# A change to a kernel

A Trainium2 kernel in raw Bass. Each change is traced through the code before it is run; then its result is given, and at the end why.

## The inputs

The reference program's inputs, by name, type and shape:

~~~text
x: float32 [8, 256, 128]
ctx_1024: float32 [8, 64, 128]
mask_BxSxS2_bk0: bool [8, 256, 64]
L0_xattn_ln1_g: float32 [128]
L0_xattn_ln1_b: float32 [128]
L0_xattn_ln2_g: float32 [128]
L0_xattn_ln2_b: float32 [128]
L0_xattn_ln3_g: float32 [128]
L0_xattn_ln3_b: float32 [128]
L0_xattn_a1_wq: float32 [128, 128]
L0_xattn_a1_wk: float32 [128, 128]
L0_xattn_a1_wv: float32 [128, 128]
L0_xattn_a1_wo: float32 [128, 128]
L0_xattn_a1_bo: float32 [128]
L0_xattn_a2_wq: float32 [128, 128]
L0_xattn_a2_wk: float32 [128, 128]
L0_xattn_a2_wv: float32 [128, 128]
L0_xattn_a2_wo: float32 [128, 128]
L0_xattn_a2_bo: float32 [128]
L0_xattn_ff_w1: float32 [128, 1024]
L0_xattn_ff_b1: float32 [1024]
L0_xattn_ff_w2: float32 [512, 128]
L0_xattn_ff_b2: float32 [128]
L0_xattn_d_q1: float32 [1]
L0_xattn_d_k1: float32 [1]
L0_xattn_d_v1: float32 [1]
L0_xattn_d_w1: float32 [1]
L0_xattn_d_q2: float32 [1]
L0_xattn_d_k2: float32 [1]
L0_xattn_d_v2: float32 [1]
L0_xattn_d_w2: float32 [1]
L1_xattn_qn_w: float32 [128]
L1_xattn_qn_b: float32 [128]
L1_xattn_cn_w: float32 [128]
L1_xattn_cn_b: float32 [128]
L1_xattn_n2_w: float32 [128]
L1_xattn_n2_b: float32 [128]
L1_xattn_q_w: float32 [128, 128]
L1_xattn_kv_w: float32 [128, 256]
L1_xattn_proj_w: float32 [128, 128]
L1_xattn_proj_b: float32 [128]
L1_xattn_fc1_w: float32 [128, 512]
L1_xattn_fc1_b: float32 [512]
L1_xattn_fc2_w: float32 [512, 128]
L1_xattn_fc2_b: float32 [128]
L2_xattn_W_qkv: float32 [384, 128]
L2_xattn_b_qkv: float32 [384]
L2_xattn_W_o: float32 [128, 128]
L2_xattn_b_o: float32 [128]
L2_xattn_ln_gamma: float32 [128]
L2_xattn_ln_beta: float32 [128]
L3_xattn_sa_wq: float32 [128, 128]
L3_xattn_sa_bq: float32 [128]
L3_xattn_sa_wk: float32 [128, 128]
L3_xattn_sa_bk: float32 [128]
L3_xattn_sa_wv: float32 [128, 128]
L3_xattn_sa_bv: float32 [128]
L3_xattn_sa_wo: float32 [128, 128]
L3_xattn_sa_bo: float32 [128]
L3_xattn_ca_wq: float32 [128, 128]
L3_xattn_ca_bq: float32 [128]
L3_xattn_ca_wk: float32 [128, 128]
L3_xattn_ca_bk: float32 [128]
L3_xattn_ca_wv: float32 [128, 128]
L3_xattn_ca_bv: float32 [128]
L3_xattn_ca_wo: float32 [128, 128]
L3_xattn_ca_bo: float32 [128]
L3_xattn_ln1_g: float32 [128]
L3_xattn_ln1_b: float32 [128]
L3_xattn_ln2_g: float32 [128]
L3_xattn_ln2_b: float32 [128]
L3_xattn_ln3_g: float32 [128]
L3_xattn_ln3_b: float32 [128]
L3_xattn_router_w: float32 [128, 8]
L3_xattn_router_b: float32 [8]
L3_xattn_e_w1: float32 [8, 128, 512]
L3_xattn_e_b1: float32 [8, 512]
L3_xattn_e_w2: float32 [8, 512, 128]
L3_xattn_e_b2: float32 [8, 128]
~~~

## The kernel

This version passes the check below. Parts that the changes do not touch are left out, as marked.

~~~python
from collections import Counter
from contextlib import ExitStack
import numpy as np
import concourse.bass as bass
from concourse import mybir
F32 = mybir.dt.float32
BF16 = mybir.dt.bfloat16
F16 = mybir.dt.float16
U8 = mybir.dt.uint8
I8 = mybir.dt.int8
ALU = mybir.AluOpType
ACT = mybir.ActivationFunctionType
AX = mybir.AxisListType
P = 128
NBATCH = 8
SEQ = 256
CTX = 64
D = 128
# ... lines 19 to 21 left out
EXPERTS = 8
FF = 512
# ... lines 24 to 29 left out
UNIT = 1024
CHUNK = 512
NCHUNK = NBATCH * SEQ // CHUNK
class Attention:
    def __init__(self, name, over_self, causal=False, masked=False, norm="pre", bias=True):
        self.name, self.over_self, self.causal, self.masked = name, over_self, causal, masked
        self.norm, self.bias = norm, bias
        self.keys = SEQ if over_self else CTX
        self.last = 4
# ... lines 39 to 73 left out
    def rounds_before(self, p, t):
        if t < 0:
            p, t = p - 1, t + self.steps
        if isinstance(p, int):
# ... lines 78 to 80 left out
    def run_quant(self, eng, step):
        def emit(p):
            for t in range(self.steps):
                step(self, p, t)
# ... lines 85 to 92 stand in the diff
        with eng.Fori(self.lo, self.hi) as p:
            emit(p)
        for p in range(self.hi, self.last):
            emit(p)
    def run(self, eng, emit):
        for p in range(self.first, self.lo):
            emit(p)
        if self.hi - self.lo > 1:
            with eng.Fori(self.lo, self.hi) as p:
# ... lines 102 to 148 left out
    def __init__(self, name, gated=False, norm="pre", experts=1):
        self.name, self.gated, self.norm, self.experts = name, gated, norm, experts
        self.tiles = FF // P * experts
        self.chain = 24 if experts > 1 else 0
LAYERS = [
# ... lines 154 to 165 left out
STACKED = ["x1", "x2", "sa", "ca"]
# ... lines 167 to 173 left out
BIASED = 8
HI_BY_VECTOR = 1
STEPS = ["q1", "k1", "v1", "w1", "q2", "k2", "v2", "w2"]
def counts(layer):
    if isinstance(layer, FeedForward):
        n = NCHUNK * layer.tiles
        c = dict(bn=NBATCH, stats=NBATCH, eps_added=NBATCH, rstd=NBATCH, z=NBATCH, x_based=NBATCH,
                 chunk_turned=NCHUNK, chunk_hT=NCHUNK, up=n, act=n, down=n if layer.experts > 1 else NCHUNK,
                 taken=NCHUNK * layer.experts)
# ... lines 183 to 205 left out
    c.update(scored=banks, maxed=banks, max_hi=n, max_split=n, max_turned=n, max_landed=n, scored_t=banks,
             exped=banks, valued=NBATCH * layer.value_steps, den_ready=NBATCH, context_ready=NBATCH)
    if layer.over_self:
        c["keyed"] = 4 * NBATCH
    else:
        c.update(staged=NBATCH, staged_v=NBATCH, ctx_done=6, ctx_hi=4, ctx_part=4, ctx_keyed=4, ctx_free=6)
        if layer.masked:
            c["staged_m"] = NBATCH
    return c
TOTAL, BASE = Counter(), []
for _layer in LAYERS:
    BASE.append(Counter(TOTAL))
# ... lines 218 to 220 left out
def following(index):
    return (LAYERS[index + 1], BASE[index + 1]) if index + 1 < len(LAYERS) else None
A1, A2 = LAYERS[0], LAYERS[1]
# ... lines 224 to 229 stand in the diff
def live(index, count=NBATCH):
    return not isinstance(index, int) or 0 <= index < count
def wait(eng, sem, value):
    if not isinstance(value, int) or value > 0:
        eng.wait_ge(sem, value)
def wait_apart(eng, sem, value, order):
    eng.wait_ge(sem, value)
    if not isinstance(value, int):
        eng.sem_inc(order, 1)
def build(nc, ins, out):
    with ExitStack() as ctx:
# ... lines 241 to 275 left out
        ff0_up = sb("ff0_up", [P, 2 * FF])
        ff0_down = sb("ff0_down", [P, FF // P, D])
        ff1_up = sb("ff1_up", [P, FF])
        ff1_down = sb("ff1_down", [P, FF // P, D])
        moe_up = sb("moe_up", [P, EXPERTS, FF])
        moe_down = sb("moe_down", [P, EXPERTS, FF // P, D])
        ff_bias = sb("ff_bias", [P, 8 + 4 + 4 * EXPERTS])
# ... lines 283 to 294 left out
        hT = sb("hT", [P, 2, SEQ])
# ... lines 296 to 329 left out
        act_g = sb("act_g", [P, 2, CHUNK])
        U = sb("U", [P, 2, CHUNK])
# ... lines 332 to 338 left out
        SC = [bank("scores0", UNIT), bank("scores1", UNIT)]
        TP = [bank("turned0"), bank("turned1")]
        CO = bank("context")
        RD = bank("rounds")
        S = {n: ctx.enter_context(nc.semaphore("s_" + n)) for n in SEMAPHORES}
# ... lines 344 to 400 left out
        def _(sp):
# ... lines 402 to 405 left out
            with sp.Fori(0, NBATCH // 2) as i:
                for u in range(2):
                    b = 2 * i + u
                    sp.wait_ge(fin["done"], b + 1)
# ... lines 410 to 412 left out
        def _(pe):
            def quant_scores(L, B, p, t):
# ... lines 415 to 417 left out
                wait(pe, S["exped"], B["exped"] + n - 1)
                if u == 0:
                    wait(pe, S["round_free"], B["round_free"] + L.rounds_before(p, t))
# ... lines 421 to 436 left out
            def quant_turn(L, B, p, t):
# ... lines 438 to 443 left out
                wait(pe, S["landed"], B["landed"] + n - 1)
# ... lines 445 to 448 left out
            def quant_values(L, B, p, t):
# ... lines 450 to 453 left out
                wait(pe, S["landed"], B["landed"] + n + 1)
# ... lines 455 to 467 left out
            def query_scores(L, B, p, t, k):
# ... lines 469 to 471 left out
                if u % 2 == 0 and k == 0:
                    wait(pe, S["round_free"], B["round_free"] + L.rounds_before(p, t - 2))
# ... lines 474 to 482 left out
                if not L.over_self:
                    for i in range(2):
                        last = pe.matmul(dst[:, 256 * i:256 * i + 256], QS[:, b, u, P * i:P * i + P],
                                         K_IN[:, b, 256 * u:256 * u + 256], start=(i == 0), stop=not L.masked,
                                         skip_group_check=True)
# ... lines 488 to 491 left out
                else:
# ... lines 493 to 495 left out
                    pe.matmul(view, QS[:, b, u, P * i:P * i + P], keys[:, heads, 0:kn], start=True, stop=False,
                              skip_group_check=True)
                    last = pe.matmul(view[:, :, kn - P:kn], ident_b[:, :],
                                     causal_b[:, 0, None, :].to_broadcast([P, 512 // kn, P]), start=False, stop=True,
                                     skip_group_check=True)
# ... lines 501 to 513 left out
            def key_scores(L, B, p, t, k):
# ... lines 515 to 522 left out
                wait(pe, S["exped"], B["exped"] + m - 1)
                if not L.over_self:
                    for h in range(2):
                        c = 256 * u + P * h
                        pe.matmul(dst[:, 256 * h:256 * h + 256], K_IN[:, b, c:c + P], q, start=(h == 0), stop=False,
                                  skip_group_check=True)
                    if L.masked:
                        pe.matmul(dst.rearrange("p (h q) -> p h q", h=2), ident_b[:, :],
                                  maskT_in[:, b, None, :].to_broadcast([P, 2, SEQ]), start=False, stop=False,
                                  skip_group_check=True)
# ... lines 533 to 535 left out
                else:
                    kt, heads, qn = (0, range(2 * k, 2 * k + 2), SEQ) if k < 2 else (1, range(4), P)
                    view = dst.rearrange("p (g q) -> p g q", q=qn)
                    for i, g in enumerate(heads):
                        c = UNIT * u + SEQ * g + P * kt
                        pe.matmul(view[:, i, :], KBD[:, b, c:c + P], q[:, SEQ - qn:SEQ], start=(i == 0), stop=False,
                                  skip_group_check=True)
                    pe.matmul(view[:, :, 0:P], ident_b[:, :],
                              causal_b[:, 1, None, :].to_broadcast([P, 512 // qn, P]), start=False, stop=False,
                              skip_group_check=True)
# ... lines 546 to 549 left out
            def values(L, B, p, t, kt):
                def products(value, ones, src, at, width, start, stop):
                    for g in range(4):
                        pe.matmul(CO[32 * g:32 * g + 32, at:at + width], value(g), src(g), start=start, stop=stop,
                                  skip_group_check=True)
# ... lines 555 to 558 left out
                if L.over_self:
# ... lines 560 to 562 left out
                    if kt == 0:
                        wait(pe, S["exped"], B["exped"] + L.banks * (n + 1))
# ... lines 565 to 579 left out
                if j == 0:
                    wait(pe, S["exped"], B["exped"] + QUADS * (batch + 1))
# ... lines 582 to 597 left out
            def round_of(L, B, p, t, j):
# ... lines 599 to 603 left out
                wait(pe, S["round_free"], B["round_free"] + at[0] - (0 if L.quant or after_hT else 1))
                bank = RDS[L.quant][at[3]]
                items = [x for x in L.rounds[t % L.per_batch][j] if live(L.batch(p, t, x[0][0]))]
                for kind, c in items:
# ... lines 608 to 619 left out
                    elif kind == "V" and L.over_self:
                        for i in range(2):
                            last = pe.matmul(dst[:, P * i:P * i + P], hT[:, b, P * i:P * i + P], w(L.name + "_v"),
# ... lines 623 to 626 left out
                    elif kind[0] == "Q" or L.over_self:
                        weight = by_unit[:, "QK".index(kind[0]), :] if L.name == "a1" else \
                            w(f"{L.name}_{kind[0].lower()}") if L.quant else stacked[:, STACKED.index(L.name), "QK".index(kind[0]), int(kind[1]), :]
                        last = pe.matmul(dst, weight, hT[:, b, :], start=True, stop=True)
                    else:
                        last = pe.matmul(dst[:, 0:CTX], w(L.name + "_k"), ctxT[:, batch, 0, :], start=True, stop=True)
# ... lines 633 to 639 stand in the diff
                    round_of(L, B, p, t, 0)
                quant_turn(L, B, p, t)
                quant_values(L, B, p, t)
                if n_rounds > 1:
                    round_of(L, B, p, t, 1)
            def attention(L, B):
# ... lines 646 to 648 left out
                for s in BANK_READERS:
                    wait(pe, S[s], B[s])
                def float_body(p):
                    for t in range(L.steps):
# ... lines 653 to 662 left out
                        else:
                            if isinstance(p, int) and (p, t) == L.context_step:
# ... lines 665 to 672 left out
            def chunk_turn(L, B, c):
                wait(pe, S["z"], B["z"] + 2 * c + 2)
                wait(pe, S["chunk_hT"], B["chunk_hT"] + c)
# ... lines 676 to 718 stand in the diff
            def experts(L, B):
                for s in BANK_READERS:
                    wait(pe, S[s], B[s])
                pe.wait_ge(weights_split, 6 * EXPERTS)
                banks = (*SQ, *SK)
                def up(c, k):
                    n, e, at = L.tiles * c + k, k // 4, P * (k % 4)
                    dst = banks[k % 4]
                    if k == 0:
                        wait(pe, S["chunk_hT"], B["chunk_hT"] + c + 1)
                    wait(pe, S["act"], B["act"] + n - 3)
                    hi, lo = up_parts[:, e, at:at + P], up_parts[:, e, FF + at:FF + at + P]
                    pe.matmul(dst, hi, h_parts[:, 0, :], start=True, stop=False)
                    pe.matmul(dst, hi, h_parts[:, 1, :], start=False, stop=False)
                    pe.matmul(dst, lo, h_parts[:, 0, :], start=False, stop=True).then_inc(S["up"], 1)
                def down(c, k):
                    n, e, first, final_ = L.tiles * c + k, k // 4, k % 4 == 0, k % 4 == 3
                    wait(pe, S["split"], B["split"] + n + 1)
                    if first:
                        wait(pe, S["taken"], B["taken"] + EXPERTS * c + e - 1)
                    at = D * (k % 4)
                    hi, lo = down_parts[:, e, at:at + D], down_parts[:, e, FF + at:FF + at + D]
                    for i in range(4):
                        dst = TP[e % 2][:, P * i:P * i + P]
                        u_hi, u_lo = (U_parts[:, k % 4, part, P * i:P * i + P] for part in range(2))
                        pe.matmul(dst, u_hi, hi, start=(first and i == 0), stop=False, skip_group_check=True)
                        pe.matmul(dst, u_hi, lo, start=False, stop=False, skip_group_check=True)
                        last = pe.matmul(dst, u_lo, hi, start=False, stop=final_, skip_group_check=True)
                    last.then_inc(S["down"], 1)
# ... lines 748 to 766 left out
                def chunk(c, following):
                    for k in range(L.tiles):
                        up(c, k)
                        if k == 16:
                            turn_combine(c)
                        if k == 22:
                            expert_bias(c)
                        if k == 26 and following:
                            chunk_turn(L, B, c + 1)
                        if k == 30 and following:
                            router(c + 1)
                        if k > 1:
                            down(c, k - 2)
                    down(c, L.tiles - 2)
                    down(c, L.tiles - 1)
                chunk_turn(L, B, 0)
                router(0)
                chunk(0, True)
                with pe.Fori(1, NCHUNK - 1) as c:
                    chunk(c, True)
                chunk(NCHUNK - 1, False)
            pe.wait_ge(loaded["a"], N_LOADS["a"])
            pe.wait_ge(setup_v, V_SETUP)
            pe.wait_ge(regrouped, 1)
# ... lines 791 to 797 stand in the diff
                    for k in range(4):
                        last = pe.transpose(CO[:, P * k:P * k + P], ctx_rows[:, k, :], ident[:, :])
                    last.then_inc(setup_t, 1)
# ... lines 801 to 804 left out
                (attention if isinstance(L, Attention) else experts if L.experts > 1 else feed_forward)(L, BASE[i])
        @block.scalar
        def _(act):
            def hi(L, B, p, t, j):
# ... lines 809 to 817 left out
                for kind, c in items:
                    which, quad, layer = "QK".index(kind[0]), int(kind[1]), STACKED.index(L.name)
                    pick = k_lo if which else q_lo
                    bias = stack_bias_lo[:, layer, which, quad:quad + 1] if L.bias else 0.0
# ... lines 822 to 824 left out
            def quant_exps(L, B, p, t):
# ... lines 826 to 832 left out
                for h in range(L.heads if L.over_self else BIASED):
                    head = slice(L.keys * h, L.keys * h + L.keys)
                    last = act.activation(E[:, ring, head], SC[t % 2][:, head], ACT.Exp,
                                          bias=neg_max[:, ring, h:h + 1], scale=scale,
# ... lines 837 to 841 left out
                last.then_inc(S["exped"], 1)
# ... lines 843 to 850 left out
            def exps(L, B, p, t, banks):
# ... lines 852 to 854 left out
                for k in banks:
# ... lines 856 to 864 left out
                    act.activation(dst, SK[(L.banks * (t - 2) + k) % 2], ACT.Exp).then_inc(S["exped"], 1)
# ... lines 866 to 883 left out
            def context_hi(L, B):
                for i, src in enumerate((*SQ, *SK)):
# ... lines 886 to 888 left out
                    bias = stack_bias_lo[:, STACKED.index(L.name), 1, i:i + 1] if L.bias else 0.0
                    act.activation(hi_part[:, i % 2, :], src, ACT.Identity, bias=bias, scale=k_lo)\
                       .then_inc(S["ctx_hi"], 1)
            def round_off(L, B, p, t):
# ... lines 893 to 897 left out
                act.activation(E16[:, ring, :], E[:, ring, :], ACT.Copy, bias=HALF).then_inc(S["rounded"], 1)
# ... lines 899 to 907 left out
            def cross_casts(L, B, p, t):
                at = L.round(p, t, 0)
                batch, b = L.batch(p, t, "Q"), L.batch(0, t, "Q") % 2
                if live(batch):
                    act.wait_ge(S["round_free"], B["round_free"] + at[0] + 1)
# ... lines 913 to 915 left out
                if live(batch):
                    act.wait_ge(S["round_free"], B["round_free"] + at[0] + 1)
# ... lines 918 to 921 left out
                        half = VC16[rows_, b, 0, DH * i:DH * i + DH]
                        dst = bass.AP(half.tensor, half.offset, [half.ap[0], [64, 4], [48, 2], [1, DH]])
                        last = act.activation(dst, src[rows_, :, :, i, :], ACT.Copy)
# ... lines 925 to 930 stand in the diff
                if not L.over_self and t % L.per_batch == 0:
                    cross_casts(L, B, p, t)
            def attention(L, B):
# ... lines 934 to 936 left out
                def float_body(p):
                    for t in range(L.steps):
# ... lines 939 to 946 left out
                        else:
                            if isinstance(p, int) and (p, t) == L.context_step:
# ... lines 949 to 953 left out
                            land_max(L, B, p, t)
                            stage(L, B, p, t)
                wait(act, S["round_free"], B["round_free"])
# ... lines 957 to 975 stand in the diff
                banks = (*SQ, *SK)
                for s in ("scored_t", "valued"):
                    act.wait_ge(S[s], B[s])
                def chunk(c):
                    for k in range(L.tiles):
                        n = L.tiles * c + k
                        act.wait_ge(S["up"], B["up"] + n + 1)
                        wait(act, S["down"], B["down"] + n - 3)
                        bias = ff_bias[:, 12 + k:13 + k]
                        last = act.activation(U_full[:, k % 4, :], banks[k % 4], ACT.Gelu, bias=bias,
                                              scale=1 / WEIGHT_SCALE)
                        if k % 4 != HI_BY_VECTOR:
                            last = act.activation(U_parts[:, k % 4, 0, :], banks[k % 4], ACT.Gelu, bias=bias,
                                                  scale=1 / WEIGHT_SCALE)
                        last.then_inc(S["act"], 1)
                chunk(0)
                with act.Fori(1, NCHUNK) as c:
# ... lines 993 to 999 stand in the diff
                (attention if isinstance(L, Attention) else experts if L.experts > 1 else feed_forward)(L, BASE[i])
        @block.vector
        def _(dve):
# ... lines 1003 to 1026 left out
            def quant_maxima(L, B, p, t):
# ... lines 1028 to 1034 left out
                biased, layer = (L.heads, 0) if L.over_self else (BIASED, 1)
                dve.tensor_scalar(neg_max[:, ring, 0:biased], neg_raw[:, ring, 0:biased],
                                  neg_scale[:, layer:layer + 1], None, ALU.mult).then_inc(S["maxed"], 1)
# ... lines 1038 to 1059 left out
            def invert_sums(L, B, p, t):
# ... lines 1061 to 1063 left out
                dve.wait_ge(S["exped"], B["exped"] + n + 2)
                sums = row_sum[:, ring, 0:L.heads]
                if not L.over_self:
                    dve.tensor_reduce(row_sum[:, ring, BIASED:], E[:, ring, CTX * BIASED:].rearrange(
                        "p r (h k) -> p r h k", k=CTX), AX.X, ALU.add).then_inc(S["row_summed"], 1)
# ... lines 1069 to 1083 left out
            def quant_land(L, B, p, t):
# ... lines 1085 to 1090 left out
                dve.tensor_scalar(PT16[:, ring, :], TP[t % 2][:, :].bitcast(F16), HALF + QMAX, -HALF, ALU.min,
                                  ALU.add).then_inc(S["landed"], 1)
            def round_of(L, B, p, t, j):
# ... lines 1094 to 1099 left out
                done = [0]
                def part(ins):
                    done[0] += 1
                    ins.then_inc(S["part"], 1)
                    dve.wait_ge(S["part"], B["part"] + m + done[0])
# ... lines 1105 to 1107 left out
                if L.quant and items[0][0] == "Q0":
                    int_items(L, B, bank, items, p, t, h, m).then_inc(S["round_free"], 1)
# ... lines 1110 to 1130 left out
                last.then_inc(S["round_free"], 1)
# ... lines 1132 to 1146 left out
            def stack_item(L, B, bank, kind, batch, c, b, h, part):
                which, quad, layer = "QK".index(kind[0]), int(kind[1]), STACKED.index(L.name)
# ... lines 1149 to 1163 left out
            def value_item(L, bank, c0, b, h, part):
# ... lines 1165 to 1173 left out
                bias = row(L.name + "_v").rearrange("p (g c) -> p g c", g=4) if L.bias else None
# ... lines 1175 to 1193 left out
            def context_keys(L, B):
                layer = STACKED.index(L.name)
# ... lines 1196 to 1212 left out
            def context_values(L, B):
                halves = [slice(0, CTX), slice(CTX, 2 * CTX)]
                bias = row(L.name + "_v").rearrange("p (g c) -> p g c", g=4) if L.bias else None
                dve.wait_ge(values_cleared, 1)
                for half, bank in enumerate((TP[0], CO)):
                    dve.wait_ge(S["ctx_done"], B["ctx_done"] + 5 + half)
                    for x in range(4):
                        dst = VCTX[:, 4 * half + x, :, :].rearrange("p (g j) c -> p g j c", g=4)
                        src = bank[:, P * x:P * x + P].rearrange("p (g c) -> p g c", g=4)
                        for i in range(4):
                            rows_, c = halves[i % 2], slice(DH * i, DH * i + DH)
                            if L.bias:
                                last = dve.tensor_tensor(dst[rows_, :, i // 2, c], src[rows_, :, c], bias[rows_, :, c],
                                                         ALU.add)
# ... lines 1227 to 1233 stand in the diff
                NB = B
                if isinstance(batch, int) and NBATCH <= batch < NBATCH + 2:
                    normed, NB, batch = True, BASE[i + 1], batch - NBATCH
                if L.name == "a1" and isinstance(p, int) and (p, t) == (0, 0):
# ... lines 1238 to 1248 left out
            def attention(L, B, after):
# ... lines 1250 to 1252 left out
                wait(dve, S["round_free"], B["round_free"])
                wait(dve, S["taken"], B["taken"])
# ... lines 1255 to 1257 left out
                def head(p, t):
                    if isinstance(p, int) and p == L.last and t == 0:
                        dve.wait_ge(S["round_free"], B["round_free"] + L.rounds_before(p, -2))
                        head_norms(*after)
                def float_body(p):
                    for t in range(L.steps):
# ... lines 1264 to 1274 left out
                        else:
                            round_of(L, B, p, t - 1, 1)
                            if isinstance(p, int) and (p, t) == L.context_step:
                                context_keys(L, B)
                            if isinstance(p, int) and (p, t) == (0, 0):
# ... lines 1280 to 1284 left out
                            norm_apply(B, batch, b, plain=L.norm == "none")
                L.run(dve, float_body)
            def chunk_hT(L, B, c):
# ... lines 1288 to 1293 stand in the diff
                def take(c):
                    dve.wait_ge(S["down"], B["down"] + c + 1)
# ... lines 1296 to 1311 stand in the diff
                            head_norms(*after)
                        if following and k == 0:
# ... lines 1314 to 1326 stand in the diff
                return X[:, batches, :, :].rearrange("p b t d -> p (b t d)")
            def next_stats(B, c):
                for b in range(2):
                    norm_stats(B, 2 * c + 2 + b, b)
            def next_norms(B, c):
                for b in range(2):
                    wait(dve, S["x_based"], B["x_based"] + 2 * c + 1 + b)
                    norm_apply(B, 2 * c + 2 + b, b)
            def final_stats(c):
                wait(dve, S["taken"], BASE[-1]["taken"] + EXPERTS * (c + 1))
# ... lines 1337 to 1342 left out
            def experts(L, B):
# ... lines 1344 to 1350 left out
                def token_parts(c):
                    wait(dve, S["up"], B["up"] + L.tiles * c)
# ... lines 1353 to 1355 left out
                    dve.tensor_tensor(h_parts[:, 1, :], h, h_parts[:, 0, :], ALU.subtract).then_inc(S["chunk_hT"], 1)
                def split(c, k):
# ... lines 1358 to 1360 left out
                    if k % 4 == HI_BY_VECTOR:
                        dve.tensor_copy(hi, u).then_inc(S["u_hi"], 1)
                        dve.wait_ge(S["u_hi"], B["u_hi"] + L.tiles // 4 * c + k // 4 + 1)
                    dve.tensor_tensor(lo, u, hi, ALU.subtract).then_inc(S["split"], 1)
                def take(c, e):
                    dve.wait_ge(S["down"], B["down"] + L.tiles * c + 4 * e + 4)
                    if e == 0:
                        dve.wait_ge(S["x_based"], B["x_based"] + 2 * c + 2)
                    wait(dve, S["taken"], B["taken"] + EXPERTS * c + e)
# ... lines 1370 to 1374 left out
                    last.then_inc(S["taken"], 1)
                def add_bias(c):
                    dve.wait_ge(S["logits"], 3 * c + 3)
                    wait(dve, S["taken"], B["taken"] + EXPERTS * c + 6)
                    x = chunk_of_x(c)
                    dve.tensor_tensor(x, CO[:, :], x, ALU.add).then_inc(S["routed"], 1)
                    dve.wait_ge(S["routed"], 3 * c + 3)
                def chunk(c, following):
                    ended = not isinstance(c, int) or c > 0
                    for k in range(L.tiles):
                        if k == 28 and following:
                            tokens(c + 1)
                        if k == L.tiles - 1 and following:
                            token_parts(c + 1)
                        split(c, k)
                        if k == 8 and following:
                            next_stats(B, c)
                        if k == 12 and following:
                            next_norms(B, c)
                        if k == 30 and following:
                            routing(c + 1, 0)
                        if k in (2, 3, 4, 5):
                            routing(c, k - 1)
                        if k == 7:
                            routing(c, 5)
                        if k == 16 and ended:
                            final_stats(c - 1)
                        if k == 20 and ended:
                            final_norms(c - 1)
                        if k == 18:
                            dve.wait_ge(S["logits"], 3 * c + 2)
                            dve.tensor_copy(combineT[:, :], CO[0:EXPERTS, :]).then_inc(S["routed"], 1)
                        if k % 4 == 3 and k > 3:
                            take(c, k // 4 - 1)
                        if k == 27:
                            add_bias(c)
                    take(c, EXPERTS - 1)
                def routing(c, part):
                    done = [(0, EXP1, 7, 11, 14, EXP2)[part]]
                    def link(ins):
                        done[0] += 1
                        ins.then_inc(S["chain"], 1)
                        dve.wait_ge(S["chain"], L.chain * c + done[0])
# ... lines 1418 to 1450 left out
                    if part == 5:
# ... lines 1452 to 1457 left out
                        TT(combine[:, :, :], v(10), v(11), ALU.add).then_inc(S["routed"], 1)
# ... lines 1459 to 1497 left out
            def setup_float(part):
# ... lines 1499 to 1537 left out
                if part == 3:
                    dve.wait_ge(setup_t, 1)
                    for i in range(2):
                        last = dve.tensor_scalar(ctxN[:, :, i, :], CO[:, :].rearrange("p (b k) -> p b k", b=NBATCH),
                                                 col("cn_g"), col("cn_b"), ALU.mult, ALU.add)
                    link(last)
# ... lines 1544 to 1550 stand in the diff
                    dve.wait_ge(float_p, P_FLOAT)
                    dve.wait_ge(loaded["rows"], N_LOADS["rows"])
                if L.name == "moe":
                    dve.wait_ge(loaded["moe"], N_LOADS["moe"])
                if L.name == "moe":
                    experts(L, BASE[i])
                else:
                    (attention if isinstance(L, Attention) else feed_forward)(L, BASE[i], following(i))
        @block.gpsimd
        def _(pool):
            def inverse_std(B, batch, b, stats="stats", eps="eps_added", sems=S):
                wait_apart(pool, sems[stats], B[stats] + batch + 1, pool_order)
                pool.tensor_scalar(veps[:, b, :], mv[:, b, :, 1], EPS, None, ALU.add).then_inc(sems[eps], 1)
# ... lines 1564 to 1624 left out
            def quad_keys(L, B, p, t):
# ... lines 1626 to 1632 left out
                for i, (kind, c) in enumerate(L.rounds[t % L.per_batch][j]):
                    wait_apart(pool, S["part"], B["part"] + at[1] + i + 1, pool_order)
                    for g in range(2, 4):
                        slot = SEQ * (4 * int(kind[1]) + g)
                        last = pool.tensor_scalar(KBD[:, b, slot:slot + SEQ], KS[:, at[3], c:c + SEQ],
                                                  in_quad[:, g:g + 1], 0.0, ALU.mult, ALU.add)
                    last.then_inc(S["keyed"], 1)
            def head_norms(L, B):
                for b in range(2):
                    if L.norm == "none":
                        pool.sem_inc(S["rstd"], 1)
                    else:
                        inverse_std(B, b, b)
# ... lines 1646 to 1651 stand in the diff
                NL, NB = L, B
                if isinstance(batch, int) and NBATCH <= batch < NBATCH + 2:
                    normed, NL, NB, batch = True, LAYERS[i + 1], BASE[i + 1], batch - NBATCH
# ... lines 1655 to 1685 left out
            def setup_float():
                pool.wait_ge(float_v, 2)
                pool.tensor_scalar(ctx_veps[:, :], ctx_mv[:, :, 1], EPS, None, ALU.add).then_inc(float_p, 1)
# ... lines 1689 to 1699 left out
                pool.wait_ge(S["valued"], BASE[2]["valued"])
                pool.memset(VCTX[:, :, :, :], 0.0).then_inc(values_cleared, 1)
            def finish(i):
                for u in range(2):
                    inverse_std(Counter(), 2 * i + u, u, "stats", "eps", fin)
                for u in range(2):
# ... lines 1706 to 1712 left out
                    pool.tensor_tensor(final[:, u, :, :], final[:, u, :, :],
                                       row("out_b")[:, None, :].to_broadcast([P, 2, D]), ALU.add).then_inc(fin["done"], 1)
            def chunk_norms(L, B, c):
                for b in range(2):
                    inverse_std(B, 2 * c + b, b)
                for b in range(2):
# ... lines 1719 to 1726 stand in the diff
                if i == 0:
                    pool.wait_ge(loaded["moe"], N_LOADS["moe"])
                    pool.wait_ge(S["gated"], TOTAL["gated"])
                parts, scaled = (up_parts, down_parts)[i % 2][:, i // 2, :], act_g[:, i % 2, :]
                pool.tensor_scalar(scaled, parts.bitcast(F32), WEIGHT_SCALE, 0.0, ALU.mult, ALU.add)\
                    .then_inc(weights_split, 1)
                pool.wait_ge(weights_split, 3 * i + 1)
                pool.tensor_scalar(parts[:, 0:FF], scaled, 1.0, 0.0, ALU.mult, ALU.add).then_inc(weights_split, 1)
                pool.wait_ge(weights_split, 3 * i + 2)
                pool.tensor_tensor(parts[:, FF:2 * FF], scaled, parts[:, 0:FF], ALU.subtract).then_inc(weights_split, 1)
# ... lines 1737 to 1749 left out
            def regroup():
# ... lines 1751 to 1755 left out
                pool.tensor_tensor(in_half[:, :], picks[:, 22:30], picks[:, 30:38], ALU.add).then_inc(regrouped, 1)
# ... lines 1757 to 1835 left out
~~~

## The check

Each version is built for the chip and then run in the instruction-level simulator with its race detector on. The run must end, and the outputs must be finite and agree with the reference within bounds. A version can fail by a data race, a semaphore race, a deadlock, NaN or inf, wrong values, a read of memory that it has not written, or a refusal by the build. The simulator fills memory that was never written with NaN and refuses most reads of bytes that still belong to an earlier tile. The race detector takes semaphore waits and drains, with what follows from them, as order. Queue order serves between TensorE's matmuls and transposes, except in the row-tile case below; on another engine it does not order a compute instruction's write after an earlier compute instruction's read, whatever the distance. It also counts as data races, when nothing orders them, two engines on one PSUM bank and 32-partition quadrant, reads included; two matmuls from different row tiles of one tiling mode into one bank and quadrant; and two Pool instructions in which different Q7 cores both read or both write the same 16 partitions, the cores being counted from each operand's start partition. A wait on an engine's compute instruction covers its earlier compute instructions. Most reads of SBUF or PSUM bytes last written under another tensor's name are refused, padding included.

## Change 1, to the kernel above

~~~diff
--- before.py
+++ after.py
@@ -85,8 +85,10 @@
         if not self.over_self:
             for layer, p, t in JOINED:
                 step(layer, p, t)
-            for p in range(1, self.last + 1):
+            for p in range(1, 4):
                 emit(p)
+            for layer, x, t in TAIL:
+                step(layer, x, t)
             return
         for p in range(self.first, self.lo):
             emit(p)
@@ -224,6 +226,10 @@
 JOINED = [(A1, A1.last, 0), (A2, -1, 1), (A1, A1.last, 1), (A2, -1, 2), (A1, A1.last, 2), (A2, -1, 3)]
 JOINED += [x for t in range(4) for x in ((A1, A1.last, 3 + t), (A2, 0, t))]
 LAST_ROUND = (A1.last, 6)
+F0 = LAYERS[2]
+TAIL = [(A2, 4, 0), (A2, 4, 1), (F0, 0, None), (A2, 4, 2), (F0, 0, 0), (A2, 4, 3), (F0, 0, 1), (A2, 5, 0), (F0, 0, 2),
+        (A2, 5, 1), (F0, 0, 3)]
+TURN_BEFORE = (4, 3)
 A2.early = sum(key[:2] < (0, 3) for key in A2.table)
 A1.late = (A1.table[(*LAST_ROUND, 0)][0], A2.early)
 assert A1.late[0] == A1.total[0] - 1
@@ -633,7 +639,21 @@
                 last.then_inc(S["round_done"], 1)
             BANK_READERS = ("exped", "maxed", "subbed", "landed", "max_landed", "context_out", "round_free", "act",
                             "gated", "taken", "chunk_hT", "routed")
+            def early_chunk(L, c, k):
+                B = BASE[LAYERS.index(L)]
+                if k is None:
+                    pe.wait_ge(S["round_free"], B["round_free"] - 2)
+                    chunk_turn(L, B, c)
+                    return
+                up(L, B, c, k)
+                if k > 0:
+                    down(L, B, c, k - 1)
             def quant_step(L, p, t):
+                if L is F0:
+                    early_chunk(L, p, t)
+                    return
+                if L is A2 and isinstance(p, int) and (p, t) == TURN_BEFORE:
+                    pe.wait_ge(S["chunk_hT"], 1)
                 B, n_rounds = BASE[LAYERS.index(L)], len(L.rounds[t % L.per_batch])
                 quant_scores(L, B, p, t)
                 if n_rounds > 0:
@@ -676,43 +696,52 @@
                 for i in range(4):
                     last = pe.transpose(RD[:, P * i:P * i + P], z[:, i // 2, i % 2, :], ident[:, :])
                 last.then_inc(S["chunk_turned"], 1)
+            def up(L, B, c, k):
+                n = L.tiles * c + k
+                dst, h = SC[k % 2], hT[:, :, :].rearrange("p a k -> p (a k)")
+                if k == 0:
+                    wait(pe, S["chunk_hT"], B["chunk_hT"] + c + 1)
+                wait(pe, S["act"], B["act"] + n - 1)
+                if L.gated:
+                    wait(pe, S["gated"], B["gated"] + n - 1)
+                    if isinstance(c, int) and (c, k) in ((0, 0), (0, 1)):
+                        pe.wait_ge(S["exped"], B["exped"] + k - 1)
+                    pe.matmul(dst[:, 512:1024], ff0_up[:, FF + P * k:FF + P * k + P], h, start=True, stop=True)
+                    last = pe.matmul(dst[:, 0:512], ff0_up[:, P * k:P * k + P], h, start=True, stop=True)
+                else:
+                    last = pe.matmul(dst[:, 0:512], ff1_up[:, P * k:P * k + P], h, start=True, stop=True)
+                last.then_inc(S["up"], 1)
+            def down(L, B, c, k):
+                done, weight = ("gated", ff0_down) if L.gated else ("act", ff1_down)
+                wait(pe, S[done], B[done] + L.tiles * c + k + 1)
+                if k == 0:
+                    wait(pe, S["taken"], B["taken"] + c)
+                    if L.gated and isinstance(c, int) and c == 0:
+                        pe.wait_ge(S["landed"], B["landed"] - 1)
+                for i in range(4):
+                    last = pe.matmul(TP[0][:, P * i:P * i + P], U[:, k % 2, P * i:P * i + P], weight[:, k, :],
+                                     start=(k == 0 and i == 0), stop=(k == L.tiles - 1), skip_group_check=True)
+                if k == L.tiles - 1:
+                    last.then_inc(S["down"], 1)
             def feed_forward(L, B):
-                for s in BANK_READERS:
-                    wait(pe, S[s], B[s])
-                n_tiles = L.tiles
-                def up(c, k):
-                    n = n_tiles * c + k
-                    dst, h = SC[k % 2], hT[:, :, :].rearrange("p a k -> p (a k)")
-                    if k == 0:
-                        wait(pe, S["chunk_hT"], B["chunk_hT"] + c + 1)
-                    wait(pe, S["act"], B["act"] + n - 1)
-                    if L.gated:
-                        wait(pe, S["gated"], B["gated"] + n - 1)
-                        pe.matmul(dst[:, 512:1024], ff0_up[:, FF + P * k:FF + P * k + P], h, start=True, stop=True)
-                        last = pe.matmul(dst[:, 0:512], ff0_up[:, P * k:P * k + P], h, start=True, stop=True)
-                    else:
-                        last = pe.matmul(dst[:, 0:512], ff1_up[:, P * k:P * k + P], h, start=True, stop=True)
-                    last.then_inc(S["up"], 1)
-                def down(c, k):
-                    done, weight = ("gated", ff0_down) if L.gated else ("act", ff1_down)
-                    wait(pe, S[done], B[done] + n_tiles * c + k + 1)
-                    if k == 0:
-                        wait(pe, S["taken"], B["taken"] + c)
-                    for i in range(4):
-                        last = pe.matmul(TP[0][:, P * i:P * i + P], U[:, k % 2, P * i:P * i + P], weight[:, k, :],
-                                         start=(k == 0 and i == 0), stop=(k == n_tiles - 1), skip_group_check=True)
-                    if k == n_tiles - 1:
-                        last.then_inc(S["down"], 1)
                 def chunk(c, following):
-                    for k in range(n_tiles):
-                        up(c, k)
+                    for k in range(L.tiles):
+                        up(L, B, c, k)
                         if k > 0:
-                            down(c, k - 1)
+                            down(L, B, c, k - 1)
+                    end(c, following)
+                def end(c, following):
                     if following:
                         chunk_turn(L, B, c + 1)
-                    down(c, n_tiles - 1)
-                chunk_turn(L, B, 0)
-                chunk(0, True)
+                    down(L, B, c, L.tiles - 1)
+                for s in BANK_READERS:
+                    if not (L.gated and s == "chunk_hT"):
+                        wait(pe, S[s], B[s])
+                if L.gated:
+                    end(0, True)
+                else:
+                    chunk_turn(L, B, 0)
+                    chunk(0, True)
                 with pe.Fori(1, NCHUNK - 1) as c:
                     chunk(c, True)
                 chunk(NCHUNK - 1, False)
@@ -791,7 +820,6 @@
             for i, L in enumerate(LAYERS):
                 if L.name == "a2":
                     pe.wait_ge(loaded["b"], N_LOADS["b"])
-                if L.name == "f0":
                     pe.wait_ge(loaded["ff"], N_LOADS["ff"])
                 if L.name == "x1":
                     pe.wait_ge(float_v, V_FLOAT - 1)
@@ -925,6 +953,10 @@
                     last.then_inc(S["v_cast"], 1)
             def quant_step(L, p, t):
                 B = BASE[LAYERS.index(L)]
+                if L is F0:
+                    if t is not None:
+                        activate(L, B, p, t)
+                    return
                 quant_take_context(L, B, p, t)
                 quant_exps(L, B, p, t)
                 round_off(L, B, p, t)
@@ -957,19 +989,22 @@
                 wait(act, S["turned"], B["turned"])
                 wait(act, S["rounded"], B["rounded"])
                 L.run(act, float_body)
+            def activate(L, B, c, k):
+                n = L.tiles * c + k
+                act.wait_ge(S["up"], B["up"] + n + 1)
+                if L.gated:
+                    wait(act, S["gated"], B["gated"] + n - 1)
+                    act.activation(act_g[:, k % 2, :], SC[k % 2][:, 512:1024], ACT.Gelu,
+                                   bias=ff_bias[:, 4 + k:5 + k]).then_inc(S["act"], 1)
+                    return
+                act.activation(U[:, k % 2, :], SC[k % 2][:, 0:512], ACT.Gelu, bias=ff_bias[:, 8 + k:9 + k])\
+                   .then_inc(S["act"], 1)
             def feed_forward(L, B):
                 def chunk(c):
                     for k in range(L.tiles):
-                        n = L.tiles * c + k
-                        act.wait_ge(S["up"], B["up"] + n + 1)
-                        if L.gated:
-                            wait(act, S["gated"], B["gated"] + n - 1)
-                            act.activation(act_g[:, k % 2, :], SC[k % 2][:, 512:1024], ACT.Gelu,
-                                           bias=ff_bias[:, 4 + k:5 + k]).then_inc(S["act"], 1)
-                            continue
-                        act.activation(U[:, k % 2, :], SC[k % 2][:, 0:512], ACT.Gelu, bias=ff_bias[:, 8 + k:9 + k])\
-                           .then_inc(S["act"], 1)
-                chunk(0)
+                        activate(L, B, c, k)
+                if not L.gated:
+                    chunk(0)
                 with act.Fori(1, NCHUNK) as c:
                     chunk(c)
             def experts(L, B):
@@ -993,7 +1028,7 @@
                     chunk(c)
             act.wait_ge(setup_v, V_SETUP)
             for i, L in enumerate(LAYERS):
-                if L.name == "f0":
+                if L.name == "a2":
                     act.wait_ge(loaded["ff"], N_LOADS["ff"])
                 if L.name == "x1":
                     act.wait_ge(float_v, V_FLOAT)
@@ -1227,7 +1262,20 @@
                             else:
                                 last = dve.tensor_copy(dst[rows_, :, i // 2, c], src[rows_, :, c])
                     last.then_inc(S["ctx_free"], 1)
+            def early_chunk(L, c, k):
+                B = BASE[LAYERS.index(L)]
+                if k is None:
+                    chunk_hT(L, B, c)
+                    return
+                gate(L, B, c, k)
+                if k == 0:
+                    next_stats(B, c)
+                if k == 2:
+                    next_norms(B, c)
             def quant_step(L, p, t):
+                if L is F0:
+                    early_chunk(L, p, t)
+                    return
                 i, o = LAYERS.index(L), t % L.per_batch
                 B, batch, b = BASE[i], L.batch(p, t, "N"), L.batch(0, t, "N") % 2
                 normed = live(batch) if L.name == "a1" else live(batch - 2, NBATCH - 2)
@@ -1288,6 +1336,11 @@
                 dve.wait_ge(S["chunk_turned"], B["chunk_turned"] + c + 1)
                 dve.tensor_scalar(hT[:, :, :].rearrange("p a k -> p (a k)"), RD[:, :], col(L.name + "_g"),
                                   col(L.name + "_b"), ALU.mult, ALU.add).then_inc(S["chunk_hT"], 1)
+            def gate(L, B, c, k):
+                n = L.tiles * c + k
+                dve.wait_ge(S["act"], B["act"] + n + 1)
+                dve.scalar_tensor_tensor(U[:, k % 2, :], SC[k % 2][:, 0:512], ff_bias[:, k:k + 1], act_g[:, k % 2, :],
+                                         ALU.add, ALU.mult).then_inc(S["gated"], 1)
             def feed_forward(L, B, after):
                 wait(dve, S["round_free"], B["round_free"])
                 wait(dve, S["taken"], B["taken"])
@@ -1296,16 +1349,11 @@
                     dve.wait_ge(S["x_based"], B["x_based"] + 2 * c + 2)
                     x = chunk_of_x(c)
                     dve.tensor_tensor(x, TP[0][:, :], x, ALU.add).then_inc(S["taken"], 1)
-                def gate(c, k):
-                    n = L.tiles * c + k
-                    dve.wait_ge(S["act"], B["act"] + n + 1)
-                    dve.scalar_tensor_tensor(U[:, k % 2, :], SC[k % 2][:, 0:512], ff_bias[:, k:k + 1], act_g[:, k % 2, :],
-                                             ALU.add, ALU.mult).then_inc(S["gated"], 1)
                 def chunk(c, following):
                     for k in range(L.tiles):
                         if L.gated:
-                            gate(c, k)
-                            if isinstance(c, int) and c == 0 and k < 3:
+                            gate(L, B, c, k)
+                            if isinstance(c, int) and c == 1 and k < 3:
                                 setup_float(k)
                         if not following and k == 1:
                             wait(dve, S["taken"], B["taken"] + c)
@@ -1314,13 +1362,20 @@
                             next_stats(B, c)
                         if following and k == 2:
                             next_norms(B, c)
+                    end(c, following)
+                def end(c, following):
                     if following:
                         chunk_hT(L, B, c + 1)
                     take(c)
-                chunk_hT(L, B, 0)
-                chunk(0, True)
-                with dve.Fori(1, NCHUNK - 1) as c:
-                    chunk(c, True)
+                if L.gated:
+                    end(0, True)
+                    chunk(1, True)
+                    chunk(2, True)
+                else:
+                    chunk_hT(L, B, 0)
+                    chunk(0, True)
+                    with dve.Fori(1, NCHUNK - 1) as c:
+                        chunk(c, True)
                 chunk(NCHUNK - 1, False)
             def chunk_of_x(c):
                 batches = slice(2 * c, 2 * c + 2) if isinstance(c, int) else bass.ds(2 * c, 2)
@@ -1544,7 +1599,7 @@
             setup()
             dve.wait_ge(loaded["x"], N_LOADS["x"])
             for i, L in enumerate(LAYERS):
-                if L.name == "f0":
+                if L.name == "a2":
                     dve.wait_ge(loaded["ff"], N_LOADS["ff"])
                 if L.name == "x1":
                     setup_float(3)
@@ -1646,6 +1701,8 @@
                 for b in range(2):
                     base(L, B, b, b)
             def quant_step(L, p, t):
+                if L is F0:
+                    return
                 i, o = LAYERS.index(L), t % L.per_batch
                 B, batch, b = BASE[i], L.batch(p, t, "N"), L.batch(0, t, "N") % 2
                 normed = live(batch) if L.name == "a1" else live(batch - 2, NBATCH - 2)
@@ -1719,8 +1776,9 @@
                     base(L, B, 2 * c + b, b)
             def feed_forward(L, B, after):
                 if L.gated:
+                    chunk_norms(L, B, 1)
                     setup_float()
-                with pool.Fori(1, NCHUNK) as c:
+                with pool.Fori(2 if L.gated else 1, NCHUNK) as c:
                     chunk_norms(L, B, c)
                 head_norms(*after)
             def split_weights(i):
~~~

### Trace

1. Diff in order.
- `run_quant`: A2 runs p = 1..3, then TAIL (eleven entries).
- F0, TAIL and TURN_BEFORE are new names.
- PE: `early_chunk` is new, and `quant_step` branches on F0. `up`/`down` are lifted out, with new waits on exped and landed. `feed_forward` starts at `end(0, True)` when gated. The ff load wait moves to a2.
- ACT: `activate` is lifted, chunk 0 is skipped when gated, and the ff wait moves.
- DVE: `early_chunk` is new and `gate` is lifted. `setup_float(k)` moves from chunk 0 to chunk 1, and chunks 1 and 2 are unrolled.
- Pool: F0 steps return. `chunk_norms(L, B, 1)` comes before `setup_float()`, then Fori from 2.
- Memory touched: RD, SC[0..1], TP[0], hT, z, act_g, U, X.

2. Are all A2 steps still emitted? Old: p = 1..last. New: 1..3, then (4,0..3), (5,0), (5,1). JOINED places A1's final round at (4,6), seven steps past its last scores step. JOINED also gives A2 (0,0..3), so four steps per p and 16 score steps, 0..15. A similar lag puts A2's last round near step 21 = (5,1). A2's `last` and its table are left out. The dropped (5,2), (5,3) would then be empty, which fits but is not printed.

3. First trip, chunk turn. After (4,1), PE runs `pe.wait_ge(S["round_free"], B["round_free"] - 2)`, then `chunk_turn`, which waits z >= B+2 and transposes into RD. The wait leaves exactly two A2 rounds outstanding. With one output round per batch and two steps per batch, rounds at (4,1), (4,3), (5,1) match: the first is freed, two remain. Could a round at (4,3) overwrite RD before DVE reads it? TURN_BEFORE is (4,3), and there PE waits chunk_hT >= 1, which `chunk_hT` posts on its read of RD. DVE's own order puts (4,1), then `chunk_hT(0)`, then (4,2), so it cannot block before PE's turn if the (4,1) round is freed in DVE's (4,1) step. Its placement inside that step is left out.

4. Does a round fall in (4,2)? `cross_casts` runs at even t and waits for round (p,t,0), but only `if live(batch)`. By (4,2) the Q and value batches lie past 7, so those items are dead. That removes the unguarded RD write, as far as the printed liveness shows.

5. hT. `chunk_hT(0)` rewrites both halves. PE reads hT in A2's Q rounds; DVE waits chunk_turned, posted by a later PE instruction. The Trainium skill says matmuls complete in program order, so earlier reads are over. Later rounds are output rounds, and a live Q item would be needed to read hT again. None is indicated.

6. z and norms. F0 batches 0 and 1 are normed inside A2 through `NBATCH <= batch < NBATCH + 2`. The norm stage leads the scores, so by step 17 both should exist. If batch 9 were normed at (4,2) instead, PE would wait on z and DVE on chunk_turned: a deadlock. The batch formula is left out, but the lead makes step 16 or earlier the natural place.

7. up(0,0) after (4,2) writes SC[0], both banks. Readers are the A2 exps and maxima. The new wait is exped >= B-1 at k=0 and exped >= B at k=1. Exps use SC[t % 2] and sixteen increments end on SC[1], so B-1 covers step 14 on SC[0] and B covers step 15 on SC[1]. DVE reads (maxed, subbed) feed those exps, so they precede. The last scores are issued at (3,3), so no wait is for something PE has yet to issue.

8. down(0,0) is issued with F0 k=1, after (4,3), into TP[0] with landed >= B-1. The reader is `quant_land` from TP[t % 2]. Is the last landing on TP[1]? If the turn lags the scores by an even number of steps, landing 15 sits on odd t, hence TP[1], and B-1 covers TP[0]. A landing 15 on TP[0] would be one that B-1 would miss. The turn's index line is left out. `quant_turn` waits landed n-1 (two-slot reuse), and `quant_values` waits n+1, which fixes neither lag. Yet by (4,3) PE has passed values of late batches, whose landed waits may cover everything: the (4,3) round follows batch 6, and values for batch 7 come before (5,1). This is the weakest point.

9. ACT and DVE trips. F0 k=0: up posts 1, ACT `activate` waits up >= 1 and posts act 1, DVE `gate` waits act >= 1 and posts gated 1. k=1: PE writes SC[1], with act >= 0 skipped. down(0) waits gated 1. DVE's gate(0) comes before DVE's (4,3), and PE's up(0) comes before PE's (4,3), so there is no cross wait. k=2: up waits act >= 1, gated >= 1; SC[0] is free. k=3: act >= 2, gated >= 2, and down(2) waits gated >= 3. U[0] is rewritten by gate(2), which follows act 3, up(2), and hence down(0), issued by PE before up(2) and complete by in-order completion. act_g[0] is rewritten after gated n-1 = 1.

10. Norm lookahead. DVE `next_stats(B, 0)` at k=0 handles batches 2 and 3, whose residuals are long finished. `next_norms` at k=2 waits x_based >= B+1, B+2, and needs rstd from Pool's `chunk_norms(1)`. Pool reaches it after its A2 steps, including (5,0) and (5,1). Do those wait on DVE's (5,1)? Pool has no live normed batch there, and its F0 entries return. The cycle closes only if an unseen tail wait exists. x_based for batches 0 and 1 was posted in A2.

11. z reuse: DVE writes z for batches 2 and 3 after its own wait on chunk_turned 1, PE's read of z. Good.

12. `end(0, True)` on PE: BANK_READERS waits include round_free, landed and context_out at their bases. B for act, gated, taken is 0. chunk_hT is left out by name and already waited. `chunk_turn(1)` waits z >= B+4 and chunk_hT >= B+1. Then down(3) waits gated 4 and posts down 1. DVE: `chunk_hT(1)` waits chunk_turned 2 and rewrites hT after up(0..3), earlier on PE. `take(0)` waits down 1. Matched, no cycle. Chunk 1's up waits act n-1 = 3 and gated 3; its down(1,0) waits taken 1.

13. Middle and last chunks. PE Fori(1,3) then 3; ACT Fori(1,4); DVE 1, 2, 3; Pool norms 1, then 2, 3. Counts per chunk match `counts`. For f1, not gated, the old paths remain.

14. setup_float: Pool does `chunk_norms(1)`, then waits float_v 2. DVE reaches parts 0..2 in chunk 1 before `next_norms(B, 1)` at k=2, which needs Pool's norms for chunk 2. Same shape as before, one chunk later; `chunk_norms(1)` needs nothing from parts 0..2.

15. Load waits for ff: run at a2 entry, before JOINED and TAIL, on PE, ACT and DVE. ff0_up, ff0_down and ff_bias are covered. Pool's bias in `base` already ran for F0 batches 0 and 1 inside A2.

16. Weighing: no printed line gives a certain fault. The riskiest new access is down(0,0) on TP[0], closed by `pe.wait_ge(S["landed"], B["landed"] - 1)` if the last landing is odd. Next comes RD, closed by the TURN_BEFORE wait. A failure would most likely be a race on TP[0] or RD, then a deadlock in the tail. The forecast is a pass.

Verdict before the run: it passes the check (chance of passing: 70 in 100).

### Result

The version passed the check. It also gave the right result on a Trainium2 chip.

## Why change 1 passed

A near version deadlocked:

~~~text
DeadlockException: Deadlock detected!
simulate(): machine quiescent with 15 timeline(s) still parked — deadlock:
  Core 0: DVE waits for PL, PL waits for DVE.
  The program has branches, so an instruction said to be still to come may never run.
  Core 0: DVE is stuck at I-11304 (TensorScalarPtr, kernel.py:1052): s_rstd (Sem107) is 18 and must be >= 19. PL I-15416 (TensorT
~~~

From that version to this one:

~~~diff
--- before.py
+++ after.py
@@ -1777,6 +1777,7 @@
             def feed_forward(L, B, after):
                 if L.gated:
+                    chunk_norms(L, B, 1)
                     setup_float()
-                with pool.Fori(1, NCHUNK) as c:
+                with pool.Fori(2 if L.gated else 1, NCHUNK) as c:
                     chunk_norms(L, B, c)
                 head_norms(*after)
~~~

The easiest place to break is the order of norms and setup between DVE and Pool. DVE's `early_chunk` at k == 2 calls `next_norms(B, 0)`, inside the TAIL. That needs Pool's rstd for F0 batches 2 and 3. DVE's `setup_float(k)` now runs only under `c == 1`, after all of that. Pool's `setup_float` begins with `pool.wait_ge(float_v, 2)`, apparently posted by those DVE parts (their bodies are left out).

The line that keeps the order is Pool's `chunk_norms(L, B, 1)` placed before `setup_float()`, with the Fori starting at 2. It posts rstd for batches 2 and 3 without waiting for the setup.

The near version lacks it, so Pool meets the setup wait first. The message has DVE stuck with `s_rstd` at 18, needing 19. Eight each for a1 and a2 plus F0 batches 0 and 1 make 18, so 19 is F0 batch 2. "PL waits for DVE" is likely the `float_v` wait, since the Pool instruction is cut off. The rule, mutual waiting on semaphores, comes from the code and the message. In chunk 1, DVE issues parts 0 to 2 before `next_norms` at k == 2, so Pool passes the wait and norms chunk 2.

The trace in hindsight. Step 2 is right to say that A2's `last` is left out: the constructor prints `self.last = 4`, but a left-out line sets it to 5 for A2. So the old loop ended at p = 5, and TAIL adds no A2 step but drops (5,2) and (5,3). Steps 10 and 14 decided it: step 10 says the lookahead "needs rstd from Pool's `chunk_norms(1)`", and step 14 places that call ahead of the `float_v` wait and says it "needs nothing from parts 0..2". Neither says that the reverse order would deadlock, and the last step ranked TP[0] and RD above it. Steps 2, 3, 4, 6, 7 and 8 rested on left-out round tables, lags or batch formulas. The pass settles for the simulator that the changed set of A2 steps, the last landing's bank and the RD rounds leave no race or hang; the separate chip run gave right results.

To carry over. When one engine's work is moved ahead of a layer boundary and a setup is postponed, list for the other engine which setup wait stands before the results that the moved work needs.
